# A change to a kernel

A Trainium2 kernel in raw Bass. Each change is traced through the code before it is run; then its result is given, and at the end why.

## The inputs

From the reference program:

~~~python
kernel_name = 'mk_seq_postln_d2_jaxref_r4_39dff5'
~~~

The reference program's inputs, by name, type and shape:

~~~text
L0_attn_x: float32 [2, 2048, 256]
L0_attn_wq: float32 [256, 256]
L0_attn_wk: float32 [64, 256]
L0_attn_wv: float32 [64, 256]
L0_attn_wo: float32 [256, 256]
L0_ffn_router_w: float32 [256, 8]
L0_ffn_router_b: float32 [8]
L0_ffn_w_c_fc: float32 [8, 256, 1024]
L0_ffn_b_c_fc: float32 [8, 1, 1024]
L0_ffn_w_gate: float32 [8, 256, 1024]
L0_ffn_b_gate: float32 [8, 1, 1024]
L0_ffn_w_c_proj: float32 [8, 1024, 256]
L0_ffn_b_c_proj: float32 [8, 1, 256]
L1_attn_wq: float32 [256, 256]
L1_attn_w_down: float32 [256, 128]
L1_attn_wk_up: float32 [128, 256]
L1_attn_wv_up: float32 [128, 256]
L1_attn_wo: float32 [256, 256]
L1_ffn_wqkv: float32 [2, 256, 1536]
L1_ffn_q_scale: float32 [2, 64]
L1_ffn_k_scale: float32 [2, 64]
L1_ffn_wo: float32 [2, 512, 256]
L1_ffn_ln_g: float32 [2, 256]
L1_ffn_ln_b: float32 [2, 256]
L1_ffn_w1: float32 [2, 256, 1364]
L1_ffn_b1: float32 [2, 1364]
L1_ffn_w2: float32 [2, 682, 256]
L1_ffn_b2: float32 [2, 256]
~~~

## The kernel

This version passes the check below. Parts that the changes do not touch are left out, as marked.

~~~python
from contextlib import ExitStack
import numpy as np
import concourse.bass as bass
from concourse import mybir
F32 = mybir.dt.float32
F32R = mybir.dt.float32r
BF16 = mybir.dt.bfloat16
U32 = mybir.dt.uint32
ALU = mybir.AluOpType
ACT = mybir.ActivationFunctionType
AX = mybir.AxisListType.X
ds = bass.ds
P = 128
B, S, D = 2, 2048, 256
TOK = B * S
NT = TOK // P
KC = D // P
CH = 512
CPB = S // CH
SUB = CH // P
NH, HD = 16, 16
GRP = 4
NG = NH // GRP
NIT = B * NG
NKV = 4
VW = 2 * HD
# ... lines 27 to 29 left out
class Semaphores:
# ... lines 31 to 36 left out
    def start(self):
        for s, first in self.new:
            if first:
                self.nc.gpsimd.sem_inc(s, first)
# ... lines 41 to 48 left out
def wait_apart(eng, semaphore, value, fence):
    eng.wait_ge(semaphore, value + 1)
    eng.sem_inc(fence, 1)
def layer0_projections(nc, sem, xT, wqT, wkT, wvT, qh, ql, kh, kl, vs):
    NKD = NKV * HD
    STORES = 2 * KC + 2 + SUB
    with ExitStack() as ctx:
        sb = lambda n, s, t: ctx.enter_context(nc.sbuf_tensor("A_" + n, s, t))
# ... lines 57 to 65 left out
        bank = [ctx.enter_context(nc.psum_tensor(f"A_b{i}", [P, CH], F32)) for i in range(8)]
# ... lines 67 to 69 left out
        fence = sem("A_fence")
        mm_done, hi_done, lo_done, ones_set = sem("A_mm"), sem("A_hi"), sem("A_lo"), sem("A_ones")
# ... lines 72 to 75 left out
        def _(pool):
            for w, src in ((wq, wqT), (wk, wkT), (wv, wvT)):
                pool.dma_start(w[:], src.rearrange("(kc p) n -> p kc n", p=P)).then_inc(w_in, 16)
            with pool.Fori(0, TOK // CH // 2) as pair:
                for u in range(2):
                    wait_apart(pool, x_used, pair * 2 + u + 1, fence)
                    pool.dma_start(x[:, u], xT_v[:, :, ds(pair * (2 * CH) + u * CH, CH)]).then_inc(x_in[u], 16)
        @block.tensor
        def _(pe):
            pe.sem_inc(x_used, 2)
            pe.wait_ge(w_in, 48)
            with pe.Fori(0, TOK // CH // 2) as pair:
                for u in range(2):
# ... lines 89 to 101 left out
                    last.then_inc(mm_done, 1)
                    pe.drain().then_inc(x_used, 1)
        @block.scalar
        def _(act):
            act.wait_ge(ones_set, 2)
            with act.Fori(0, TOK // CH // 2) as pair:
                for u in range(2):
                    n = pair * 2 + u
                    act.wait_ge(mm_done, n + 2)
# ... lines 111 to 120 left out
        def _(dve):
            dve.sem_inc(banks_used, 2)
# ... lines 123 to 152 left out
def attention(nc, sem, tag, nk, qh, ql, kh, kl, vs, mask_qk, mask_kq, ident_bf, ident, m_rows, ot):
    R = 4 * HD
# ... lines 155 to 169 left out
    with ExitStack() as ctx:
        sb = lambda n, s, t: ctx.enter_context(nc.sbuf_tensor(tag + n, s, t))
# ... lines 172 to 192 left out
        m_out, m_in, fence = sem(tag + "m_out"), sem(tag + "m_in"), sem(tag + "fence")
# ... lines 194 to 201 left out
        def _(pool):
            for dst, src in ((mqk, mask_qk), (mkq, mask_kq), (idb, ident_bf)):
                pool.dma_start(dst[:], src).then_inc(c_in, 16)
            pool.dma_start(idf[:], ident).then_inc(c_in, 16)
            def load(i, s):
                for r, (a, c) in enumerate(((qh, kh), (qh, kl), (ql, kh), (ql, kl))):
# ... lines 208 to 210 left out
                    pool.dma_start(ks[s][r * HD:(r + 1) * HD, :, :].bitcast(F32),
                                   c[ds(i * (nk * HD), nk * HD), :].rearrange("(h e) t -> e h t", e=HD)
                                   ).then_inc(q_in[s], 16)
                pool.dma_start(v[s][:], vs[ds(i * S, S), :].rearrange("(kb p) (h e) -> p kb h e", p=P, e=VW)
# ... lines 215 to 217 left out
            with pool.Fori(0, NIT // 2 - 1) as pair:
                for s in range(2):
                    wait_apart(pool, ld_free, pair * 2 + s + 1, fence)
                    load(pair * 2 + s + 2, s)
        @block.sync
        def _(sp):
# ... lines 224 to 229 left out
            def outs(i):
                for c in range(NC4):
                    sp.wait_ge(o_done, i * NC4 + c + 3)
                    sp.dma_start(ot[ds(i * P, P), c * CH:(c + 1) * CH], o[:, c % 2]).then_inc(o_out[c % 2], 16)
# ... lines 234 to 244 left out
        def _(pe):
            def maxima(i, s, a, z):
                for j in range(a, z):
                    qb, kc, w, heads = pieces[j]
# ... lines 249 to 251 left out
                    for n, h in enumerate(heads):
# ... lines 253 to 261 left out
            def weigh(i, s, t):
# ... lines 263 to 268 left out
                for h in range(GRP):
                    last = pe.matmul(po[qc % 2][VW * h:VW * (h + 1), off:CH], v[s][:, kb, h % nk],
# ... lines 271 to 333 left out
        def _(dve):
            def maxima(i, a, z):
                for j in range(a, z):
                    qb, kc, w, heads = pieces[j]
                    dve.wait_ge(s_max, i * NP + j + 2)
                    dve.tensor_reduce(mpart[:, heads[0]:heads[-1] + 1, qb, kc],
                                      pm[j % 2][:, 0:len(heads) * w].rearrange("p (h k) -> p h k", k=w),
# ... lines 341 to 345 left out
            def m_lo(i):
                dve.wait_ge(mh_done, i + 2)
                dve.scalar_tensor_tensor(mlo[:], pm[0][0:GRP * NQ, 0:P], -1.0, mhi[:].bitcast(F32),
                                         ALU.mult, ALU.subtract).then_inc(ml_done, 1)
# ... lines 350 to 363 left out
            dve.sem_inc(max_done, 2)
            dve.sem_inc(o_done, 1)
            dve.sem_inc(pv_done, 2)
# ... lines 367 to 376 left out
                for s in range(2):
                    step(pair * 2 + s, True)
            step(NIT - 2, True)
            step(NIT - 1, False)
E_, HID_E = 8, 1024
TOPK = 2
CAP = int(1.2 * TOPK * S // E_)
ROWS = B * CAP
class Chain:
    def __init__(self, eng, semaphore, per):
        self.eng, self.sem, self.per, self.n, self.base = eng, semaphore, per, 0, 0
    def start(self, i):
        self.base, self.n = i * self.per, 0
    def link(self, ins):
        self.n += 1
        ins.then_inc(self.sem, 1)
# ... lines 393 to 406 stand in the diff
        xnT = sb("xnT", [P, KC, CH], F32)
        st = sb("st", [P, SUB, 6], F32)
        mv = sb("mv", [P, SUB, 2], F32)
        sd = sb("sd", [P, SUB], F32)
        rs = sb("rs", [P, SUB], F32)
        eps = sb("eps", [P, 1], F32)
        idf = sb("idf", [P, P], F32)
        rw = sb("rw", [P, KC, E_], F32)
        rb = sb("rb", [P, E_], F32)
        pb = [ctx.enter_context(nc.psum_tensor(f"{tag}pb{i}", [P, CH], F32)) for i in range(5)]
        w_in, a_in = sem(tag + "w_in", 0), [sem(f"{tag}a_in{u}", 0) for u in range(2)]
        c_ready, mm_done = sem(tag + "c_ready"), sem(tag + "mm_done")
# ... lines 419 to 425 stand in the diff
        def chunks(eng, body):
            with eng.Fori(0, B) as b:
                with eng.Fori(0, CPB // 2) as pair:
                    for u in range(2):
                        body(b * CPB + pair * 2 + u, b, pair, u)
        @block.gpsimd
        def _(pool):
            pool.dma_start(wo[:], woT.rearrange("(kc p) n -> p kc n", p=P)).then_inc(w_in, 16)
            pool.dma_start(idf[:], ident).then_inc(w_in, 16)
            pool.memset(eps[:], EPS).then_inc(eps_set, 1)
            if router:
                pool.dma_start(rw[:], router[0].rearrange("(kc p) n -> p kc n", p=P)).then_inc(w_in, 16)
                pool.dma_start(rb[:], router[1]).then_inc(w_in, 16)
# ... lines 439 to 459 stand in the diff
                    pe.wait_ge(n_done, n + 2)
                    for c in range(KC):
                        for s in range(SUB):
                            last = pe.transpose(pb[2 + c][:, s * P:(s + 1) * P], xn[:, s, c * P:(c + 1) * P], idf[:])
                    last.then_inc(t_done, 1)
                    pe.wait_ge(xt_done, n + 2)
                    for s in range(SUB):
                        for c in range(KC):
                            last = pe.matmul(pb[4][:, s * E_:(s + 1) * E_], xnT[:, c, s * P:(s + 1) * P], rw[:, c],
                                             start=c == 0, stop=c == KC - 1)
                    last.then_inc(lg_done, 1)
            chunks(pe, body)
        @block.scalar
        def _(act):
            act.wait_ge(eps_set, 2)
            def body(n, b, pair, u):
# ... lines 476 to 481 stand in the diff
                    for c in range(KC):
                        last = act.activation(xnT[:, c], pb[2 + c][:], ACT.Copy)
                    last.then_inc(xt_done, 1)
# ... lines 485 to 499 stand in the diff
                                             X[:, ds(n * SUB + 2 * k, 2), :], ALU.add)
                    ch.link(last)
                for s in range(SUB):
                    last = dve.bn_stats(st[:, s], y[:, s])
                ch.link(last)
                dve.sem_inc(fence, 1)
                for s in range(SUB):
                    last = dve.bn_aggr(mv[:, s], st[:, s])
                last.then_inc(var_done, 1)
                dve.wait_ge(sd_done, n + 2)
                ch.link(dve.reciprocal(rs[:], sd[:]))
                dve.wait_ge(x_copied, n + 1)
                if router:
                    dve.wait_ge(t_done, n + 1)
                if xp is not None:
                    dve.wait_ge(st_done, n * (16 * SUB) + 1)
                for s in range(SUB):
                    last = dve.tensor_scalar(xn[:, s], y[:, s], mv[:, s, 0:1], rs[:, s:s + 1], ALU.subtract, ALU.mult)
                    if s == SUB - 1:
                        last.then_inc(n_done, 1)
                    else:
                        ch.link(last)
                if router:
                    dve.wait_ge(lg_done, n + 2)
                    ch.link(dve.tensor_tensor(router[2][:, ds(n * SUB, SUB), :],
                                              pb[4][:, 0:SUB * E_].rearrange("p (s e) -> p s e", e=E_),
                                              rb[:].unsqueeze(1).to_broadcast([P, SUB, E_]), ALU.add))
                ch.end()
            chunks(dve, body)
# ... lines 529 to 541 stand in the diff
    QT = S // P
    SEQ = NK * QT
    with ExitStack() as ctx:
        sb = lambda n, s, t: ctx.enter_context(nc.sbuf_tensor("D_" + n, s, t))
        m8 = sb("m8", [P, NT, 8], F32)
        i8 = sb("i8", [P, NT, 8], U32)
        ixf = sb("ixf", [P, NK, NT], F32)
        oh = sb("oh", [P, B, NK, QT, E_], F32)
        trs = sb("trs", [P, P], F32)
        on = sb("on", [P, P], F32)
        io = sb("io", [P, E_], F32)
        ca = sb("ca", [P, B, SEQ, E_], F32)
        cb = sb("cb", [P, B, SEQ, E_], F32)
        pos = sb("pos", [P, B, SEQ, E_], F32)
        pf = sb("pf", [P, B, NK, QT], F32)
        base = sb("base", [P, B, NK, QT], F32)
        of = sb("of", [P, B, NK, QT], F32)
        g = sb("g", [P, B, NK, QT], F32)
        dif = sb("dif", [P, NT], F32)
        e2 = sb("e2", [P, NT], F32)
        den = sb("den", [P, NT], F32)
        pc = ctx.enter_context(nc.psum_tensor("D_pc", [P, CH], F32))
        pt = ctx.enter_context(nc.psum_tensor("D_pt", [P, CH], F32))
        c_in, dch, oh_done, cum_done = sem("D_c_in", 0), sem("D_dch"), sem("D_oh"), sem("D_cum")
# ... lines 566 to 569 left out
        def _(sp):
            for dst, src in ((trs, tri), (on, ones), (io, iota8)):
# ... lines 572 to 584 left out
        def _(dve):
            n = [0]
            def link(ins):
                n[0] += 1
                ins.then_inc(dch, 1)
                dve.wait_ge(dch, n[0] + 1)
            dve.wait_ge(c_in, 48)
            for t in range(NT):
                last = dve.max(m8[:, t], LG[:, t])
            link(last)
            for t in range(NT):
                last = dve.max_index(i8[:, t], m8[:, t], LG[:, t])
            link(last)
# ... lines 598 to 600 left out
            link(last)
            for b in range(B):
                for k in range(NK):
                    last = dve.tensor_tensor(
                        oh[:, b, k], io[:].unsqueeze(1).to_broadcast([P, QT, E_]),
                        ixf[:, k, b * QT:(b + 1) * QT].unsqueeze(2).to_broadcast([P, QT, E_]), ALU.is_equal)
            last.then_inc(oh_done, 1)
            dve.wait_ge(cum_done, 2)
            tot = pt[:].rearrange("p (b s e) -> p b s e", b=B, e=E_)
            link(dve.memset(ca[:, :, 0:1], 0.0))
            link(dve.tensor_copy(ca[:, :, 1:SEQ], tot[:, :, 0:SEQ - 1]))
            a, c, step = ca, cb, 1
            while step < SEQ:
                dve.tensor_copy(c[:, :, 0:step], a[:, :, 0:step])
                link(dve.tensor_tensor(c[:, :, step:SEQ], a[:, :, step:SEQ], a[:, :, 0:SEQ - step], ALU.add))
                a, c, step = c, a, step * 2
            link(dve.tensor_tensor(pos[:], pc[:].rearrange("p (b s e) -> p b s e", b=B, e=E_), a[:], ALU.add))
            link(dve.tensor_tensor(c[:], pos[:], oh[:].rearrange("p b k t e -> p b (k t) e"), ALU.mult))
            link(dve.tensor_reduce(pf[:].rearrange("p b k t -> p b (k t)"), c[:], AX, ALU.add))
            for b in range(B):
                for k in range(NK):
                    last = dve.tensor_scalar(base[:, b, k], ixf[:, k, b * QT:(b + 1) * QT], float(ROWS),
                                             float(b * CAP - 1), ALU.mult, ALU.add)
            link(last)
            link(dve.tensor_scalar(of[:], pf[:], float(CAP), float(E_ * ROWS), ALU.is_gt, ALU.mult))
            link(dve.tensor_scalar(g[:], pf[:], float(CAP), None, ALU.min))
            link(dve.tensor_tensor(of[:], of[:], pf[:], ALU.add))
# ... lines 628 to 630 left out
            link(dve.tensor_scalar(den[:], e2[:], 1.0, None, ALU.add))
            link(dve.reciprocal(prob[:, 0], den[:]))
            link(dve.tensor_tensor(prob[:, 1], e2[:], prob[:, 0], ALU.mult))
HT = HID_E // P
XT = -(-ROWS // P)
LAST = ROWS - (XT - 1) * P
def experts(nc, sem, X, slot_s, ein, eout, wfc, bfc, wgate, bgate, wproj, bproj, ident):
    chunks = [(t, min(SUB, XT - t)) for t in range(0, XT, SUB)]
    NCH = len(chunks)
# ... lines 640 to 642 left out
    with ExitStack() as ctx:
        sb = lambda n, s, t: ctx.enter_context(nc.sbuf_tensor("E_" + n, s, t))
# ... lines 645 to 663 left out
        fence = sem("E_fence")
# ... lines 665 to 669 left out
        def _(pool):
            for b in range(B):
                for k in range(TOPK):
                    for q in range(S // P):
                        pool.indirect_dma_start(ein, bass.IndirectOffsetOnAxis(slot_s[:, b, k, q:q + 1], 0),
                                                X[:, b * (S // P) + q], None, bounds_check=E_ * ROWS - 1,
                                                oob_is_err=False).then_inc(sent, 16)
            pool.wait_ge(sent, 16 * B * TOPK * (S // P))
            def load(e, s):
# ... lines 679 to 687 left out
                pool.dma_start(bp[:, s], bproj[ds(e, 1), :].to_broadcast([P, D])).then_inc(e_in[s], 16)
            with pool.Fori(0, E_ // 2) as pair:
                for s in range(2):
                    wait_apart(pool, e_used, pair * 2 + s + 1, fence)
                    load(pair * 2 + s, s)
        def every(eng, body):
            with eng.Fori(0, E_ // 2) as pair:
                for s in range(2):
                    e = pair * 2 + s
                    for c, (t, k) in enumerate(chunks):
                        body(pair, e, s, c, t, k, width(t, k), e * NCH + c, (s * NCH + c) % 2)
        @block.tensor
        def _(pe):
            pe.sem_inc(e_used, 2)
            pe.wait_ge(c_in, 16)
            def body(pair, e, s, c, t, k, w, q, par):
# ... lines 704 to 728 left out
                if c == NCH - 1:
                    pe.wait_ge(o_done, q + 2)
                    pe.sem_inc(e_used, 1)
# ... lines 732 to 737 left out
            def body(pair, e, s, c, t, k, w, q, par):
                act.wait_ge(t_done, q + 2)
                for h in range(KC):
                    last = act.activation(xT[:, par, h, 0:w], pT[h][:, 0:w], ACT.Copy)
                last.then_inc(xt_done, 1)
                for ht in range(HT):
                    act.wait_ge(hg_done, q * HT + ht + 2)
                    act.activation(hs[:, ht % 2, 0:w], pH[ht % 2][:, 0:w], ACT.Identity, bias=bf[:, s, ht:ht + 1]
                                   ).then_inc(hs_done, 1)
                    if ht == 0:
                        act.wait_ge(o_mm, q + 1)
                    else:
                        silu(q, ht - 1, w)
                silu(q, HT - 1, w)
            every(act, body)
        @block.vector
        def _(dve):
            dve.sem_inc(z_done, 2)
            dve.sem_inc(a_done, 2)
            def body(pair, e, s, c, t, k, w, q, par):
                for ht in range(HT):
                    dve.wait_ge(hs_done, q * HT + ht + 2)
                    dve.wait_ge(a_done, q * HT + ht + 2)
                    dve.scalar_tensor_tensor(z[:, ht % 2, 0:w], pG[ht % 2][:, 0:w], bg[:, s, ht:ht + 1],
                                             hs[:, ht % 2, 0:w], ALU.add, ALU.mult).then_inc(z_done, 1)
                dve.wait_ge(o_mm, q + 2)
                dve.wait_ge(o_out, e * (16 * (NCH + 1)) + 16 * c + 1)
                for j in range(k):
                    r = min(P, ROWS - (t + j) * P)
                    last = dve.tensor_tensor(ob[0:r, j], pO[j // 2][0:r, j % 2 * D:(j % 2 + 1) * D], bp[0:r, s], ALU.add)
                last.then_inc(o_done, 1)
            every(dve, body)
        @block.sync
        def _(sp):
            sp.dma_start(idf[:], ident).then_inc(c_in, 16)
            def body(pair, e, s, c, t, k, w, q, par):
                sp.wait_ge(o_done, q + 2)
                rows = e * ROWS + t * P
                whole = k if w == k * P else k - 1
                sp.dma_start(eout[ds(rows, whole * P), :].rearrange("(t p) c -> p t c", p=P), ob[:, 0:whole]
                             ).then_inc(o_out, 16)
                if whole < k:
                    sp.dma_start(eout[ds(rows + whole * P, LAST), :], ob[0:LAST, whole]).then_inc(o_out, 16)
            every(sp, body)
            sp.wait_ge(o_out, 16 * (NCH + 1) * E_ + 1)
def combine_and_project(nc, sem, X, eout, slot_g, prob, cos, sin, wq, wqs, wdown, wk, wks, wv, ident,
# ... lines 784 to 786 left out
    RJ = 2 * KC
    PER = 1 + (SUB - 1) + 2 * RJ + 3
    STORES = 2 * RJ + SUB
    with ExitStack() as ctx:
        sb = lambda n, s, t: ctx.enter_context(nc.sbuf_tensor("F_" + n, s, t))
        Y = sb("Y", [P, NT, TOPK, D], F32)
        y = sb("y", [P, SUB, D], F32)
        xn = sb("xn", [P, SUB, D], F32)
# ... lines 795 to 800 left out
        eps = sb("eps", [P, 1], F32)
# ... lines 802 to 806 left out
        si = sb("si", [P, S], F32)
# ... lines 808 to 813 left out
        pb = [ctx.enter_context(nc.psum_tensor(f"F_pb{i}", [P, CH], F32)) for i in range(8)]
        c_in, got, eps_set = sem("F_c_in", 0), sem("F_got", 0), sem("F_eps")
        var_done, sd_done, n_done, x_copied = sem("F_var"), sem("F_sd"), sem("F_n"), sem("F_xc")
        t_done, xt_done, l_done, lat_done = sem("F_t"), sem("F_xt"), sem("F_l"), sem("F_lat")
        r_mm, r_read, r_done, hi_done, lo_done = sem("F_rmm"), sem("F_rr"), sem("F_r"), sem("F_hi"), sem("F_lo")
        v_mm, v_done, stored, dch, fence = sem("F_vmm"), sem("F_v"), sem("F_st"), sem("F_dch"), sem("F_fence")
        sem.start()
        block = ctx.enter_context(nc.Block())
        def chunks(eng, body):
            with eng.Fori(0, B) as b:
                with eng.Fori(0, CPB) as c:
                    body(b * CPB + c, b, c)
        @block.gpsimd
        def _(pool):
            pool.memset(eps[:], EPS).then_inc(eps_set, 1)
            pool.memset(v[:], 1.0).then_inc(eps_set, 1)
# ... lines 830 to 836 left out
        def _(pe):
            pe.wait_ge(c_in, 16 * 9)
            def body(n, b, c):
                pe.wait_ge(n_done, n + 2)
# ... lines 841 to 869 left out
        def _(act):
            act.wait_ge(eps_set, 3)
            def body(n, b, c):
                act.wait_ge(var_done, n + 2)
                act.activation(sd[:], mv[:, :, 1], ACT.Sqrt, bias=eps[:]).then_inc(sd_done, 1)
                act.wait_ge(n_done, n + 2)
                act.activation(X[:, ds(n * SUB, SUB), :], xn[:], ACT.Copy).then_inc(x_copied, 1)
# ... lines 877 to 882 left out
                act.activation(lat[:], pb[2][0:LAT], ACT.Copy).then_inc(lat_done, 1)
# ... lines 884 to 894 left out
        def _(dve):
            ch = Chain(dve, dch, 2 * SUB + 2 + SUB - 1 + RJ - 1)
            dve.wait_ge(c_in, 16 * 9)
            dve.wait_ge(got, 16 * NT * TOPK)
            dve.sem_inc(r_read, 2)
            def body(n, b, c):
# ... lines 901 to 915 left out
                dve.sem_inc(fence, 1)
                for s in range(SUB):
                    last = dve.bn_aggr(mv[:, s], st[:, s])
                last.then_inc(var_done, 1)
# ... lines 920 to 923 left out
                for s in range(SUB):
                    last = dve.tensor_scalar(xn[:, s], y[:, s], mv[:, s, 0:1], rs[:, s:s + 1], ALU.subtract, ALU.mult)
                    if s == SUB - 1:
                        last.then_inc(n_done, 1)
# ... lines 928 to 947 left out
        def _(sp):
            sp.dma_start(idf[:], ident).then_inc(c_in, 16)
# ... lines 950 to 955 left out
            sp.dma_start(si[:], sin).then_inc(c_in, 16)
            vs_v = vs.rearrange("(bb g t) e -> bb t g e", bb=B, g=NG)
            def body(n, b, c):
                sp.wait_ge(lo_done, n + 2)
                for j in range(RJ):
                    for dst, src in (((qh, hi), (ql, lo)) if j < KC else ((kh, hi), (kl, lo))):
                        sp.dma_start(dst[ds(b * D + j % KC * P, P), ds(c * CH, CH)], src[:, j].bitcast(F32)
                                     ).then_inc(stored, 16)
                sp.wait_ge(v_done, n + 2)
                for s in range(SUB):
                    sp.dma_start(vs_v[ds(b, 1), ds(c * CH + s * P, P)].rearrange("o t g e -> (o t) g e"),
                                 v[:, s]).then_inc(stored, 16)
            chunks(sp, body)
            sp.wait_ge(stored, 16 * STORES * (TOK // CH) + 1)
LH, LD = 8, 64
# ... lines 971 to 976 left out
PADS = S + 1
# ... lines 978 to 984 left out
def local_projections(nc, sem, tag, xp, wqkv, tab, scales, ident, qT, kT, ve):
    W2 = 2 * INNER
    NB = 2 * LH
    with ExitStack() as ctx:
        sb = lambda n, s, t: ctx.enter_context(nc.sbuf_tensor(tag + n, s, t))
# ... lines 990 to 995 left out
        R = sb("R", [P, 2, WIN, LD], F32)
# ... lines 997 to 1013 left out
        v_done, stored, dch = sem(tag + "v"), [sem(f"{tag}st{u}") for u in range(2)], sem(tag + "dch")
# ... lines 1015 to 1023 left out
        def _(sp):
            sp.dma_start(w[:], wqkv.rearrange("(kc p) n -> p kc n", p=P)).then_inc(c_in, 16)
            sp.dma_start(tb[:], tab.rearrange("(k w p) d -> p k w d", p=P, w=WIN)).then_inc(c_in, 16)
            sp.dma_start(sc[:].rearrange("p k d -> p (k d)"), scales.to_broadcast([P, 2 * LD])).then_inc(c_in, 16)
            sp.dma_start(idf[:], ident).then_inc(c_in, 16)
            def body(m, b, pair):
                for u in range(2):
                    sp.wait_ge(t_done, m * 2 + u + 1)
                    row = b * PADS + pair * (2 * P) + u * P
                    sp.dma_start(h[:, u, 0:P], xp[ds(row + 1, P), 0:P]).then_inc(h_in[u], 16)
                    sp.dma_start(h[:, u, P:D], xp[ds(row, P), P:D]).then_inc(h_in[u], 16)
                for u in range(2):
                    sp.wait_ge(ev_done, m * 2 + u + 2)
                    col = P + pair * (2 * P) + u * P
                    sp.dma_start(qT[ds(b * INNER, INNER), ds(pair * (2 * P) + u * P, P)].rearrange(
                        "(g p) t -> p g t", p=P), tT[:, u, 0]).then_inc(stored[u], 16)
                    sp.dma_start(kT[ds(b * INNER, INNER), ds(col, P)].rearrange("(g p) t -> p g t", p=P), tT[:, u, 1]
                                 ).then_inc(stored[u], 16)
                    sp.dma_start(ve[ds(b * PADW + col, P), :], v[:, u].rearrange("p h e -> p (h e)")
                                 ).then_inc(stored[u], 16)
# ... lines 1044 to 1077 left out
            def body(m, b, pair):
                for u in range(2):
                    act.wait_ge(t_done, m * 2 + u + 2)
                    act.activation(hT[:, u].rearrange("p k t -> p (k t)"), ph[u][:, 0:D], ACT.Copy).then_inc(ht_done, 1)
                for u in range(2):
                    act.wait_ge(qk_mm, m * 2 + u + 2)
                    act.activation(sq[:, u], pqk[u][:].rearrange("p j c -> p (j c)"), ACT.Square).then_inc(sq_done, 1)
                    act.wait_ge(ss_done, m * 2 + u + 2)
                    act.activation(nr[:, u], ss[:, u], ACT.Sqrt).then_inc(nr_done, 1)
                    act.wait_ge(v_mm, m * 2 + u + 2)
                    act.wait_ge(stored[u], m * (16 * NST) + 1)
                    act.activation(v[:, u, :, 0:LD], pv[u][:].rearrange("p (h e) -> p h e", e=LD), ACT.Copy
                                   ).then_inc(v_done, 1)
                for u in range(2):
                    act.wait_ge(qt_done, m * 2 + u + 2)
                    act.activation(tT[:, u].rearrange("p j g t -> p j (g t)"), pqk[u][:], ACT.Copy).then_inc(ev_done, 1)
# ... lines 1094 to 1097 left out
            def body(m, b, pair):
                for u in range(2):
                    pool.wait_ge(qn_done, m * 2 + u + 2)
                    H = LD // 2
                    for a, z in ((0, H), (H, 0)):
                        last = pool.tensor_tensor(
                            t2[:, u, :, :, a:a + H], qn[:, u, :, :, z:z + H],
                            R[:, :, ds(pair * 2 + u, 1), a:a + H].to_broadcast([P, 2, LH, H]), ALU.mult)
                    last.then_inc(t2_done, 1)
            pairs(pool, body)
        @block.vector
        def _(dve):
# ... lines 1110 to 1119 left out
            ch = Chain(dve, dch, 6)
            def body(m, b, pair):
                ch.start(m)
                for u in range(2):
                    dve.wait_ge(sq_done, m * 2 + u + 2)
                    dve.tensor_reduce(ss[:, u], sq[:, u].rearrange("p (n e) -> p n e", e=LD), AX, ALU.add
                                      ).then_inc(ss_done, 1)
                    dve.wait_ge(nr_done, m * 2 + u + 2)
                    ch.link(dve.tensor_scalar(nr[:, u], nr[:, u], 1e-12, None, ALU.max))
                    ch.link(dve.reciprocal(rn[:, u], nr[:, u]))
                    dve.wait_ge(t2_done, m * 2 + u + 1)
                    dve.tensor_tensor(qn[:, u].rearrange("p j h e -> p (j h) e"),
                                      pqk[u][:].rearrange("p j (h e) -> p (j h) e", e=LD),
                                      rn[:, u].unsqueeze(2).to_broadcast([P, NB, LD]), ALU.mult).then_inc(qn_done, 1)
                    dve.wait_ge(qn_done, m * 2 + u + 2)
                    dve.wait_ge(qt_done, m * 2 + 1)
                    ch.link(dve.tensor_tensor(t1[:, u], qn[:, u],
                                              A[:, :, ds(pair * 2 + u, 1), :].to_broadcast([P, 2, LH, LD]), ALU.mult))
                    dve.wait_ge(t2_done, m * 2 + u + 2)
                    dve.tensor_tensor(t1[:, u], t1[:, u], t2[:, u], ALU.add).then_inc(r_done, 1)
            pairs(dve, body)
def local_attention(nc, sem, tag, qT, kT, ve, wo, masks, ident_bf, ident, X, xp):
# ... lines 1142 to 1144 left out
    with ExitStack() as ctx:
        sb = lambda n, s, t: ctx.enter_context(nc.sbuf_tensor(tag + n, s, t))
# ... lines 1147 to 1154 left out
        cx = sb("cx", [P, LH, LD], F32)
        cT = sb("cT", [P, PAIRS, P], F32)
        xn = sb("xn", [P, 2, D], F32)
# ... lines 1158 to 1166 left out
        t_done, te_done, o_mm, cx_done = sem(tag + "t"), [sem(f"{tag}te{i}") for i in range(2)], sem(tag + "omm"), sem(tag + "cx")
        ct_mm, ct_done, w_mm, x_done = sem(tag + "ctm"), sem(tag + "ct"), sem(tag + "wmm"), sem(tag + "x")
        fence = sem(tag + "fence")
        x_out, xc, dch = [sem(f"{tag}xo{u}") for u in range(2)], sem(tag + "xc"), sem(tag + "dch")
# ... lines 1171 to 1180 left out
        def _(pool):
# ... lines 1182 to 1184 left out
            def body(n, b, win, m, u):
                wait_apart(pool, used, n + 1, fence)
                pool.dma_start(q[:, u], qT[ds(b * INNER, INNER), ds(win * P, P)].rearrange("(g p) t -> p g t", p=P)
                               ).then_inc(in_[u], 16)
                pool.dma_start(k[:, u], kT[ds(b * INNER, INNER), ds(win * P, 2 * P)].rearrange(
                    "(g p) t -> p g t", p=P)).then_inc(in_[u], 16)
                pool.dma_start(v[:, u], ve[ds(b * PADW + win * P, 2 * P), :].rearrange("(s p) e -> p s e", p=P)
                               ).then_inc(in_[u], 16)
            tiles(pool, body)
        @block.tensor
        def _(pe):
            pe.sem_inc(used, 2)
# ... lines 1197 to 1244 left out
        def _(act):
# ... lines 1246 to 1251 left out
            def both(n, m, u, nxt):
# ... lines 1253 to 1261 left out
                act.activation(X[:, ds(n, 1), :], xn[:, u:u + 1], ACT.Copy).then_inc(xc, 1)
            skewed(act, lambda n, m: exps(0, 0), both)
        @block.vector
        def _(dve):
            ch = Chain(dve, dch, 1)
            def maxima(n, u):
# ... lines 1268 to 1270 left out
                dve.tensor_scalar(nm[:, u], mx[:, u], -8.0, None, ALU.mult).then_inc(nm_done, 1)
# ... lines 1272 to 1296 left out
        def _(sp):
            def body(n, b, win, m, u):
                sp.wait_ge(x_done, n + 2)
                sp.dma_start(xp[ds(b * PADS + win * P + 1, P), :], xn[:, u]).then_inc(x_out[u], 16)
# ... lines 1301 to 1303 left out
def gated_unit(nc, sem, tag, xp, lng, lnb, w1, b1a, b1g, w2, b2, ident, X, xp_out, xp_first, out):
    NCK = TOK // CH
    final = out is not None
    with ExitStack() as ctx:
        sb = lambda n, s, t: ctx.enter_context(nc.sbuf_tensor(tag + n, s, t))
# ... lines 1309 to 1331 left out
        eps = sb("eps", [P, 1], F32)
# ... lines 1333 to 1338 left out
        var, sdd, n_done, t_done = sem(tag + "var"), sem(tag + "sdd"), sem(tag + "n"), sem(tag + "t")
        xt_done, ag_mm, gl_done, hid_done = sem(tag + "xt"), sem(tag + "ag"), sem(tag + "gl"), sem(tag + "hid")
        o_mm, y_done, x_done, xc = sem(tag + "omm"), sem(tag + "y"), sem(tag + "x"), sem(tag + "xc")
        var2, sdd2, eps_set = sem(tag + "var2"), sem(tag + "sdd2"), sem(tag + "eps")
        fence = sem(tag + "fence")
        dch, och, x_out = sem(tag + "dch"), sem(tag + "och"), [sem(f"{tag}xo{u}") for u in range(2)]
# ... lines 1345 to 1355 left out
        def chunks(eng, body):
            with eng.Fori(0, B) as b:
                with eng.Fori(0, CPB // 2) as pair:
                    for u in range(2):
                        body(b * CPB + pair * 2 + u, b, pair * 2 + u, b * (CPB // 2) + pair, u)
# ... lines 1361 to 1363 left out
        def _(pool):
            pool.memset(eps[:], EPS).then_inc(eps_set, 1)
# ... lines 1366 to 1370 left out
            def body(n, b, c, m, u):
                wait_apart(pool, n_done, n, fence)
                row = b * PADS + c * CH
                pool.dma_start(h[:, u, :, 0:P], xp[ds(row + 1, CH), 0:P].rearrange("(s p) c -> p s c", p=P)
                               ).then_inc(h_in[u], 16)
                pool.dma_start(h[:, u, :, P:D], xp[ds(row, CH), P:D].rearrange("(s p) c -> p s c", p=P)
                               ).then_inc(h_in[u], 16)
                if final:
                    wait_apart(pool, x_free, n + 1, fence)
                    pool.dma_start(x0[:, u], xp_first[ds(row + 1, CH), :].rearrange("(s p) c -> p s c", p=P)
                                   ).then_inc(x0_in[u], 16)
            chunks(pool, body)
        @block.tensor
        def _(pe):
            pe.wait_ge(c_in, 16 * NC_IN)
            def turn(n):
                pe.wait_ge(n_done, n + 3)
# ... lines 1388 to 1392 left out
            def body(n, m, u, nxt):
                pe.wait_ge(xt_done, n + 2)
                for j in range(FT):
                    pe.wait_ge(hid_done, n * FT + j + 2)
                    r = rows(j)
                    for bank, off in ((pG, HIDF), (pA, 0)):
                        for kc in range(KC):
                            last = pe.matmul(bank[j % 2][0:r, :], W1[:, kc, off + j * P:off + j * P + r], hT[:, u, kc],
                                             start=kc == 0, stop=kc == KC - 1)
                    last.then_inc(ag_mm, 1)
                if nxt:
                    turn(n + 1)
                pe.wait_ge(hid_done, (n + 1) * FT + 3)
                pe.wait_ge(y_done, n + 1)
                for s in range(SUB):
                    for j in range(FT):
                        r = rows(j)
                        last = pe.matmul(pO[s // 2][:, s % 2 * D:(s % 2 + 1) * D], hid[0:r, j, s * P:(s + 1) * P],
                                         W2[0:r, j], start=j == 0, stop=j == FT - 1)
                last.then_inc(o_mm, 1)
            skewed(pe, turn, body)
        @block.scalar
        def _(act):
            act.wait_ge(c_in, 16 * NC_IN)
            act.wait_ge(eps_set, 2)
            def norm(n, u):
                act.wait_ge(var, n + 2)
                act.activation(sd[:], mv[:, :, 1], ACT.Sqrt, bias=eps[:]).then_inc(sdd, 1)
# ... lines 1421 to 1425 left out
            def body(n, m, u, nxt):
                for j in range(FT):
                    r = rows(j)
                    act.wait_ge(ag_mm, n * FT + j + 2)
                    act.wait_ge(hid_done, n * FT + j + 2)
                    act.activation(gl[0:r, j % 2], pG[j % 2][0:r, :], ACT.Gelu, bias=bg[0:r, j:j + 1]
                                   ).then_inc(gl_done, 1)
                if nxt:
                    norm(n + 1, 1 - u)
                if final:
                    act.wait_ge(var2, n + 2)
                    act.activation(sd2[:], mv2[:, :, 1], ACT.Sqrt, bias=eps[:]).then_inc(sdd2, 1)
                else:
                    act.wait_ge(x_done, n + 2)
                    act.activation(X[:, ds(n * SUB, SUB), :], y2[:, u], ACT.Copy).then_inc(xc, 1)
            skewed(act, lambda n: norm(0, 0), body)
        @block.vector
        def _(dve):
            NL, OL = 2, (4 if final else 0)
            cn, co = Chain(dve, dch, NL), Chain(dve, och, OL)
            dve.wait_ge(c_in, 16 * NC_IN)
            dve.sem_inc(n_done, 1)
            if final:
                dve.sem_inc(x_free, 2)
            dve.sem_inc(hid_done, 2)
            def norm(n, m, u):
# ... lines 1452 to 1455 left out
                cn.link(last)
                dve.sem_inc(fence, 1)
# ... lines 1458 to 1461 left out
                cn.link(dve.reciprocal(rs[:], sd[:]))
                dve.wait_ge(t_done, n + 1)
                for s in range(SUB):
                    last = dve.tensor_scalar(hn[:, s], h[:, u, s], mv[:, s, 0:1], rs[:, s:s + 1], ALU.subtract, ALU.mult)
                last.then_inc(n_done, 1)
                cn.end()
            def body(n, m, u, nxt):
                for j in range(FT):
# ... lines 1470 to 1473 left out
                    dve.scalar_tensor_tensor(hid[0:r, j], pA[j % 2][0:r, :], ba[0:r, j:j + 1], gl[0:r, j % 2],
                                             ALU.add, ALU.mult).then_inc(hid_done, 1)
# ... lines 1476 to 1479 left out
                for k in range(2):
                    last = dve.tensor_tensor(y[:, 2 * k:2 * k + 2], pO[k][:].rearrange("p (s c) -> p s c", c=D),
                                             bb[:].unsqueeze(1).to_broadcast([P, 2, D]), ALU.add)
# ... lines 1483 to 1485 left out
                if final:
                    co.link(dve.tensor_tensor(y[:], y[:], X[:, ds(n * SUB, SUB), :], ALU.add))
                    dve.wait_ge(x0_in[u], m * 16 + 16)
                    co.link(dve.tensor_tensor(y[:], y[:], x0[:, u], ALU.add))
                    for s in range(SUB):
                        last = dve.bn_stats(st2[:, s], y[:, s])
                    co.link(last)
                    dve.sem_inc(fence, 1)
# ... lines 1494 to 1497 left out
                    co.link(dve.reciprocal(rs2[:], sd2[:]))
                    for s in range(SUB):
                        last = dve.tensor_scalar(y2[:, u, s], y[:, s], mv2[:, s, 0:1], rs2[:, s:s + 1], ALU.subtract,
                                                 ALU.mult)
                    last.then_inc(x_done, 1)
                    dve.drain().then_inc(x_free, 1)
                else:
                    dve.wait_ge(xc, n + 1)
                    dve.tensor_tensor(y2[:, u], y[:], X[:, ds(n * SUB, SUB), :], ALU.add).then_inc(x_done, 1)
# ... lines 1507 to 1511 left out
        def _(sp):
            def body(n, b, c, m, u):
                sp.wait_ge(x_done, n + 2)
                if final:
                    dst = out[ds(n * CH, CH), :]
                else:
                    dst = xp_out[ds(b * PADS + c * CH + 1, CH), :]
                sp.dma_start(dst.rearrange("(s p) c -> p s c", p=P), y2[:, u]).then_inc(x_out[u], 16)
            chunks(sp, body)
            for u in range(2):
                sp.wait_ge(x_out[u], 16 * (NCK // 2) + 1)
def clear_buffers(nc, sem, ein, xps, kT, ve):
    WIDTH = E_ * ROWS * D // P
    CUT = 8
    with ExitStack() as ctx:
# ... lines 1527 to 1534 left out
        def _(sp):
            sp.wait_ge(zeroed, 2)
            flat = ein.rearrange("r c -> (r c)").rearrange("(p w) -> p w", p=P)
            n = 0
            for i in range(CUT):
                sp.dma_start(flat[:, i * (WIDTH // CUT):(i + 1) * (WIDTH // CUT)], z[:]).then_inc(cleared, 16)
                n += 1
            for b in range(B):
                for xp in xps:
                    sp.dma_start(xp[b * PADS:b * PADS + 1, :], z[0:1, 0:D]).then_inc(cleared, 16)
                    n += 1
                sp.dma_start(ve[b * PADW:b * PADW + P, :], z[:, 0:LH * VE]).then_inc(cleared, 16)
                sp.dma_start(kT[b * INNER:(b + 1) * INNER, 0:P].rearrange("(g p) t -> p g t", p=P),
                             z[:, 0:PAIRS * P].rearrange("p (g t) -> p g t", g=PAIRS)).then_inc(cleared, 16)
                n += 2
            sp.wait_ge(cleared, 16 * n + 1)
def build(nc, d, out):
    with ExitStack() as ctx:
# ... lines 1553 to 1558 stand in the diff
        slot_g = keep("slot_g", [P, B, TOPK, S // P], U32)
        prob = keep("prob", [P, TOPK, NT])
        ein, eout = scratch("ein", (E_ * ROWS, D)), scratch("eout", (E_ * ROWS, D))
        xp = [scratch(f"xp{i}", (B * PADS, D)) for i in range(3)]
        lqT, lkT = scratch("lqT", (B * INNER, S)), scratch("lkT", (B * INNER, PADW))
        lve = scratch("lve", (B * PADW, LH * VE))
        m_rows = scratch("m_rows", (2, GRP * S))
        ot = scratch("ot", (NIT * P, S))
        clear_buffers(nc, sem, ein, xp, lkT, lve)
        qh, ql = scratch("qh0", (B * D, S)), scratch("ql0", (B * D, S))
        kh, kl = scratch("kh0", (B * NKV * HD, S)), scratch("kl0", (B * NKV * HD, S))
# ... lines 1570 to 1576 stand in the diff
                d["ident"])
        qh1, ql1 = scratch("qh1", (B * D, S)), scratch("ql1", (B * D, S))
        kh1, kl1 = scratch("kh1", (B * D, S)), scratch("kl1", (B * D, S))
        vs1 = scratch("vs1", (NIT * S, GRP * VW))
        combine_and_project(nc, sem, X, eout, slot_g, prob, d["rope_cos"], d["rope_sin"], d["a1_wq"], d["a1_wqs"],
                            d["a1_wd"], d["a1_wk"], d["a1_wks"], d["a1_wv"], d["ident"], qh1, ql1, kh1, kl1, vs1)
# ... lines 1583 to 1589 stand in the diff
                              d[f"l{l}_scales"], d["ident"], lqT, lkT, lve)
            local_attention(nc, sem, f"J{l}_", lqT, lkT, lve, d[f"l{l}_wo"], d["windows"], d["ident_bf"], d["ident"],
                            X, xp[1])
            gated_unit(nc, sem, f"K{l}_", xp[1], d[f"l{l}_lng"], d[f"l{l}_lnb"], d[f"l{l}_w1"], d[f"l{l}_b1a"],
                       d[f"l{l}_b1g"], d[f"l{l}_w2"], d[f"l{l}_b2"], d["ident"], X, xp[2] if l == 0 else None,
                       xp[0], out if l else None)
def shape_constants():
    c = {}
    i = np.arange(P)
    c["ident"] = np.eye(P, dtype=np.float32)
    c["ones"] = np.ones((P, P), np.float32)
    c["tri"] = (i[:, None] <= i[None, :]).astype(np.float32)
    c["iota8"] = np.tile(np.arange(E_, dtype=np.float32), (P, 1))
    page = i // PAGE
    bf = mybir.dt.np(BF16)
    c["ident_bf"] = np.eye(P).astype(bf)
    causal = np.where(i[None, :] > i[:, None], NEG, 0.0)
# ... lines 1607 to 1609 left out
    before = np.where(i[None, :] < i[:, None], NEG, 0.0)
    c["windows"] = np.concatenate([np.concatenate([before if t % WIN else np.full((P, P), NEG), causal], 1)
                                   for t in range(NT)]).astype(bf)
    inv = 1.0 / 10000.0 ** (np.arange(0, HD, 2, dtype=np.float32) / HD)
    ang = np.outer(np.arange(S, dtype=np.float32), inv)
    pair = i % HD // 2
# ... lines 1616 to 1619 left out
    freq = np.arange(S, dtype=np.float32)[:, None] * (1.0 / 10000.0 ** (half / LD)).astype(np.float32)[None, :]
    freq = np.concatenate([freq, freq], -1)
    base = (half + np.float32(0.4 * LD)) / np.float32(1.4 * LD)
    power = (np.arange(S, dtype=np.float32) - S // 2) / np.float32(P // 2)
# ... lines 1624 to 1629 left out
def laid_out(v):
# ... lines 1631 to 1635 left out
    cols = lambda w: w.reshape(-1, P).T
    d["router_w"] = a["L0_ffn_router_w"]
    d["router_b"] = np.broadcast_to(a["L0_ffn_router_b"], (P, E_))
# ... lines 1639 to 1648 left out
    d["a1_wd"], d["a1_wv"], d["a1_wo"] = a["L1_attn_w_down"], a["L1_attn_wv_up"], a["L1_attn_wo"]
    for l in range(2):
# ... lines 1651 to 1653 left out
        d[f"l{l}_lng"], d[f"l{l}_lnb"] = cols(g("ln_g")), cols(g("ln_b"))
        b1 = np.zeros((2, FT * P), np.float32)
        b1[:, :HIDF] = g("b1").reshape(2, HIDF)
        d[f"l{l}_b1a"], d[f"l{l}_b1g"] = cols(b1[0]), cols(b1[1])
        d[f"l{l}_b2"] = g("b2").reshape(1, D)
    return d
def kernel(**inputs):
# ... lines 1661 to 1669 left out
    return r.results[0]["out_0"].reshape(B, S, D)
~~~

## The check

Each version is built for the chip and then run in the instruction-level simulator with its race detector on. The run must end, and the outputs must be finite and agree with the reference within bounds. A version can fail by a data race, a semaphore race, a deadlock, NaN or inf, wrong values, a read of memory that it has not written, or a refusal by the build. The simulator fills memory that was never written with NaN and refuses most reads of bytes that still belong to an earlier tile. The race detector takes semaphore waits and drains, with what follows from them, as order. Queue order serves between TensorE's matmuls and transposes, except in the row-tile case below; on another engine it does not order a compute instruction's write after an earlier compute instruction's read, whatever the distance. It also counts as data races, when nothing orders them, two engines on one PSUM bank and 32-partition quadrant, reads included; two matmuls from different row tiles of one tiling mode into one bank and quadrant; and two Pool instructions in which different Q7 cores both read or both write the same 16 partitions, the cores being counted from each operand's start partition. A wait on an engine's compute instruction covers its earlier compute instructions. Most reads of SBUF or PSUM bytes last written under another tensor's name are refused, padding included.

## Change 1, to the kernel above

~~~diff
--- before.py
+++ after.py
@@ -393,14 +393,14 @@
         self.eng.wait_ge(self.sem, self.base + self.n + 1)
     def end(self):
         assert self.n == self.per, self.n
-def attention_output(nc, sem, tag, ot, woT, x_src, X, ident, router, xp):
-    NLN = 2 + 1 + 2 + SUB
+def attention_output(nc, sem, tag, ot, woT, x_src, X, ident, router, xp, inverse):
     with ExitStack() as ctx:
         sb = lambda n, s, t: ctx.enter_context(nc.sbuf_tensor(tag + n, s, t))
         num = sb("num", [P, 2, KC, CH], F32)
         den = sb("den", [P, 2, KC, CH], F32)
-        rec = sb("rec", [P, KC, CH], F32)
-        cx = sb("cx", [P, KC, CH], F32)
+        sums = sb("sums", [P, CH], F32)
+        inv = sb("inv", [P, CH], F32)
+        cx = sb("cx", [P, 2, KC, CH], F32)
         wo = sb("wo", [P, KC, D], F32)
         y = sb("y", [P, SUB, D], F32)
         xn = sb("xn", [P, SUB, D], F32)
@@ -419,7 +419,7 @@
         var_done, sd_done, n_done = sem(tag + "var"), sem(tag + "sd"), sem(tag + "n_done")
         t_done, xt_done, lg_done, lg_out = sem(tag + "t"), sem(tag + "xt"), sem(tag + "lg"), sem(tag + "lgo")
         x_copied, st_done, dch, fence = sem(tag + "xc"), sem(tag + "st"), sem(tag + "dch"), sem(tag + "fence")
-        eps_set = sem(tag + "eps")
+        eps_set, sums_in, inv_done, inv_out = sem(tag + "eps"), sem(tag + "si", 0), sem(tag + "id"), sem(tag + "io")
         sem.start()
         block = ctx.enter_context(nc.Block())
         wcount = 2 + (2 if router else 0) + (1 if x_src is not None else 0)
@@ -439,21 +439,19 @@
             if x_src is not None:
                 pool.dma_start(X[:], x_src.rearrange("(t p) c -> p t c", p=P)).then_inc(w_in, 16)
             def body(n, b, pair, u):
-                wait_apart(pool, c_ready, n, fence)
-                for m in range(KC):
-                    o = ot[ds(b * (NH * VW) + m * (NH * VW // KC), NH * VW // KC),
-                           ds(pair * (2 * CH) + u * CH, CH)].rearrange("(h r) t -> h r t", r=VW)
-                    pool.dma_start(num[:, u, m], o[:, 0:HD]).then_inc(a_in[u], 16)
-                    pool.dma_start(den[:, u, m], o[:, HD:VW]).then_inc(a_in[u], 16)
+                wait_apart(pool, a_in[u], b * (CPB // 2 * 64) + pair * 64 + 63, fence)
+                wait_apart(pool, mm_done, n, fence)
+                pool.tensor_tensor(cx[:, u], num[:, u], den[:, u], ALU.mult).then_inc(c_ready, 1)
             chunks(pool, body)
         @block.tensor
         def _(pe):
             pe.wait_ge(w_in, wcount * 16)
             def body(n, b, pair, u):
-                pe.wait_ge(c_ready, n + 3)
+                pe.wait_ge(c_ready, n + 2)
+                pe.wait_ge(var_done, n + 1)
                 for s in range(SUB):
                     for c in range(KC):
-                        last = pe.matmul(pb[s // 2][:, s % 2 * D:(s % 2 + 1) * D], cx[:, c, s * P:(s + 1) * P],
+                        last = pe.matmul(pb[s // 2][:, s % 2 * D:(s % 2 + 1) * D], cx[:, u, c, s * P:(s + 1) * P],
                                          wo[:, c], start=c == 0, stop=c == KC - 1)
                 last.then_inc(mm_done, 1)
                 if router:
@@ -476,6 +474,10 @@
                 act.wait_ge(var_done, n + 2)
                 act.activation(sd[:], mv[:, :, 1], ACT.Sqrt, bias=eps[:]).then_inc(sd_done, 1)
                 act.wait_ge(n_done, n + 2)
+                if xp is not None:
+                    for s in range(SUB):
+                        act.dma_start(xp[ds(b * (S + 1) + pair * (2 * CH) + u * CH + s * P + 1, P), :], xn[:, s]
+                                      ).then_inc(st_done, 16)
                 act.activation(X[:, ds(n * SUB, SUB), :], xn[:], ACT.Copy).then_inc(x_copied, 1)
                 if router:
                     act.wait_ge(t_done, n + 2)
@@ -485,15 +487,12 @@
             chunks(act, body)
         @block.vector
         def _(dve):
-            ch = Chain(dve, dch, 5 + SUB - 1 + (1 if router else 0))
+            ch = Chain(dve, dch, 4 + SUB - 1 + (1 if router else 0))
+            dve.wait_ge(sums_in, 16)
+            dve.reciprocal(inv[:], sums[:]).then_inc(inv_done, 1)
             dve.wait_ge(w_in, wcount * 16)
-            dve.sem_inc(c_ready, 1)
             def body(n, b, pair, u):
                 ch.start(n)
-                dve.wait_ge(a_in[u], b * (CPB // 2 * 64) + pair * 64 + 64)
-                dve.wait_ge(mm_done, n + 1)
-                ch.link(dve.reciprocal(rec[:], den[:, u]))
-                dve.tensor_tensor(cx[:], num[:, u], rec[:], ALU.mult).then_inc(c_ready, 1)
                 dve.wait_ge(mm_done, n + 2)
                 for k in range(2):
                     last = dve.tensor_tensor(y[:, 2 * k:2 * k + 2], pb[k][:].rearrange("p (s c) -> p s c", c=D),
@@ -529,13 +528,22 @@
             dve.wait_ge(x_copied, TOK // CH + 1)
         @block.sync
         def _(sp):
+            def body(n, b, pair, u):
+                sp.wait_ge(c_ready, n)
+                for m in range(KC):
+                    cols = ds(pair * (2 * CH) + u * CH, CH)
+                    o = ot[ds(b * (NH * VW) + m * (NH * VW // KC), NH * VW // KC), cols].rearrange(
+                        "(h r) t -> h r t", r=VW)
+                    sp.dma_start(num[:, u, m], o[:, 0:HD]).then_inc(a_in[u], 16)
+                    sp.dma_start(den[:, u, m], inverse[ds(b * NH + m * (NH // KC), NH // KC), cols].unsqueeze(1)
+                                 .to_broadcast([NH // KC, HD, CH])).then_inc(a_in[u], 16)
+            heads = ot.rearrange("(g r) t -> g r t", r=VW)[:, HD]
+            sp.dma_start(sums[:], heads.rearrange("g (q t) -> g q t", t=CH)).then_inc(sums_in, 16)
+            sp.wait_ge(inv_done, 2)
+            sp.dma_start(inverse.rearrange("g (q t) -> g q t", t=CH), inv[:]).then_inc(inv_out, 16)
+            sp.wait_ge(inv_out, 17)
+            chunks(sp, body)
             if xp is not None:
-                def body(n, b, pair, u):
-                    sp.wait_ge(n_done, n + 2)
-                    for s in range(SUB):
-                        sp.dma_start(xp[ds(b * (S + 1) + pair * (2 * CH) + u * CH + s * P + 1, P), :], xn[:, s]
-                                     ).then_inc(st_done, 16)
-                chunks(sp, body)
                 sp.wait_ge(st_done, 16 * SUB * (TOK // CH) + 1)
 def route(nc, sem, LG, tri, iota8, ones, slot_s, slot_g, prob):
     NK = TOPK
@@ -1553,6 +1561,7 @@
         sem = Semaphores(nc)
         keep = lambda n, s, t=F32: ctx.enter_context(nc.sbuf_tensor(n, s, t))
         scratch = lambda n, s: nc.dram_tensor(n, s, F32).ap()
+        inverse = scratch("inverse", (B * NH, S))
         X = keep("X", [P, NT, D])
         LG = keep("LG", [P, NT, E_])
         slot_s = keep("slot_s", [P, B, TOPK, S // P], U32)
@@ -1570,7 +1579,8 @@
         vs = scratch("vs0", (NIT * S, VW))
         layer0_projections(nc, sem, d["xT"], d["a0_wqT"], d["a0_wkT"], d["a0_wvT"], qh, ql, kh, kl, vs)
         attention(nc, sem, "B_", 1, qh, ql, kh, kl, vs, d["causal"], d["causalT"], d["ident_bf"], d["ident"], m_rows, ot)
-        attention_output(nc, sem, "C_", ot, d["a0_woT"], d["x"], X, d["ident"], (d["router_w"], d["router_b"], LG), None)
+        attention_output(nc, sem, "C_", ot, d["a0_woT"], d["x"], X, d["ident"], (d["router_w"], d["router_b"], LG), None,
+                         inverse)
         sem.clear()
         route(nc, sem, LG, d["tri"], d["iota8"], d["ones"], slot_s, slot_g, prob)
         experts(nc, sem, X, slot_s, ein, eout, d["w_fc"], d["b_fc"], d["w_gate"], d["b_gate"], d["w_proj"], d["b_proj"],
@@ -1583,7 +1593,7 @@
         sem.clear()
         attention(nc, sem, "G_", GRP, qh1, ql1, kh1, kl1, vs1, d["paged"], d["pagedT"], d["ident_bf"], d["ident"],
                   m_rows, ot)
-        attention_output(nc, sem, "H_", ot, d["a1_wo"], None, X, d["ident"], None, xp[0])
+        attention_output(nc, sem, "H_", ot, d["a1_wo"], None, X, d["ident"], None, xp[0], inverse)
         for l in range(2):
             sem.clear()
             local_projections(nc, sem, f"I{l}_", xp[0] if l == 0 else xp[2], d[f"l{l}_wqkv"], d["xpos"],
~~~

### Trace

1. Hunks in order.
 - Signature gains `inverse`. `rec` goes, `sums` and `inv` ([128,512]) arrive, and `cx` is doubled.
 - Semaphores `sums_in` (start 0), `inv_done` and `inv_out` (start 1) are added.
 - The Pool body now multiplies `num` by `den` into `cx[:, u]`, where before it loaded them.
 - PE waits `c_ready` n+2 and `var_done` n+1, and reads `cx[:, u, c, ...]`.
 - ACT issues the `xp` stores.
 - DVE computes `inv` once and loses its two per-chunk instructions; the chain constant goes from 5 to 4.
 - SP loads the sums, stores `inverse`, then loads `num`/`den` per chunk.
 - `build` adds DRAM `inverse` [32,2048] and passes it twice.

2. Shapes of the sums. `ot` has NIT*P = 1024 rows; with r=32 there are 32 groups. `[:, HD]` gives [32,2048], and the split gives [32,4,512], which is 128 rows of 512 for `sums`. The old code already paired `num[:, u, m]` [128,512] with `o[:, 0:HD]` [8,16,512], so this element pairing is accepted. Partition is 4g+q on the load and again on the store of `inv`, so `inverse[g, q*512+t]` is the reciprocal of head g's sum.

3. Is `den` the right head? For b=1, m=1 the numerator rows start at 512+256 = 768, so g=24. The inverse rows start at 16+8 = 24. Each is repeated over 16 rows, and partition h*16+r matches the numerator. The old code read rows HD..31 of each head as denominators. Their being equal depends on the ones columns of `vs`; `pool.memset(v[:], 1.0)` shows this for layer 1, while layer 0's fill is in left-out lines. `ones_set` there points the same way.

4. Write before read of `inv` and `inverse`. SP's load raises `sums_in` to 16 and DVE waits 16. The reciprocal moves `inv_done` from 1 to 2 and SP waits 2. The store moves `inv_out` from 1 to 17 and SP waits 17 before any chunk load. The Trainium skill's DMA page says only a completion wait orders a dependent DMA, and `sp.wait_ge(inv_out, 17)` is that wait. The source repeats elements and the destination does not, which is allowed.

5. SP loads against the Pool reads. `c_ready` starts at 1 and rises once per chunk. At n=0 SP waits ≥0, at n=1 ≥1: both go. At n=2 it waits ≥2, so chunk 0's multiply has completed, the last reader of slot 0. At n=7 it waits ≥7, meaning chunks 0..5 are done, and slot 1 was last read by chunk 5. The zero threshold at n=0 is new among the printed loop waits, which are all at least 1; semantically it is simply met. The Trainium skill does not say that a zero wait is illegal.

6. `a_in[u]`: four DMAs make 64 per visit. The Pool waits are 64, 128, 192 and 256 for the four visits of each u (b*128+pair*64+64). Can two visits share the count in flight? The next visit to u is issued only after the multiply that waited for the previous 64, so no.

7. `cx` slots. Pool at n waits `mm_done` ≥ n+1, so matmuls through n-1 are complete. Slot u was last read at n-2. PE waits `c_ready` ≥ n+2, so multiply n is complete. Both operands and the output are SBUF fp32 starting at partition 0, legal on Pool, and each Q7 core stays on its own partitions. Cycle check: Pool n needs mm n-1, which needs multiply n-1 and var n-2; DVE n-2 needs mm n-2. The counts only point backwards.

8. PSUM. `pb[0]` and `pb[1]` are overwritten by mm n; DVE reads them in the y adds of n-1. Formerly the c_ready signal from DVE ordered that. Now `pe.wait_ge(var_done, n + 1)` requires bn_aggr of n-1, which follows both adds. For n=0 it is met by the start value. In the router form, `pb[4]` for chunk n is written after `n_done` n+2, which covers DVE's logits read of n-1. `pb[2]` and `pb[3]` still go through `xt_done`.

9. Did the removed, linked `rec` reciprocal order anything else on DVE? The last tensor_scalar of n-1 reads `y[:, 3]`, `mv` and `rs` and carries only `n_done`. In H_ there is no router link afterwards, and PE's chain reaches only var n-1. So `y` writes of chunk n could overtake that read. The k=0 add writes `y[:, 0:2]`, whose readers s=0 and s=1 were linked. Then `ch.link(last)` is indented inside `for k in range(2)`, so its wait comes before the k=1 add. A wait on a compute instruction covers the engine's earlier compute instructions, so the s=3 read is finished before `y[:, 2:4]` is written. That link saves it.

10. Chain count: two adds, one bn_stats, one reciprocal, three tensor_scalars = 7 = 4+SUB-1; with the router 8. The old total had one more, the reciprocal. `ch.end()` holds. `st`, `mv` and `rs` are rewritten only after those links.

11. ACT stores. They follow `act.wait_ge(n_done, n + 2)`, which covers all four writes of `xn`. DVE rewrites `xn` for n only after `st_done` ≥ 64n+1, that is all 4n stores, and after `x_copied`. Thus stores of two chunks never share the count. The final SP wait is 16*4*8+1 = 513. Plain DMAs are legal from ACT, and the addresses equal the removed SP ones.

12. Reuse of `inverse` in H_. C_'s reads all completed before Pool's multiplies, through `a_in`; SP then rewrites it in a later block, with whole phases between. Space grows by 4 KiB per partition in a phase whose printed tensors are far below the limit. `NLN` has no printed reader. The three added semaphores per phase are few.

13. Weighing. No printed line leaves an access unordered. The riskiest new access is DVE's overwrite of `y[:, 2:4]` after losing the reciprocal link, closed by the `ch.link(last)` inside the k loop; next is the PSUM rewrite, closed by `var_done`. What remains is the zero threshold on SP and the left-out ones of layer 0. The forecast is a pass.

Verdict before the run: it passes the check (chance of passing: 82 in 100).

### Result

The version passed the check.

## Why change 1 passed

A near version failed with a data race:

~~~text
PsumBankConflict: PSUM bank conflict (core 0): PE WRITE(H_pb0) and the earlier DVE READ(H_pb0) both use PSUM bank 0, partitions 0-31, and nothing orders them: the earlier instruction is DVE instruction #3171 and engine PE is only synchronized with DVE instructions through #3170.
Prior Instruction I-20322 : DVE TensorTensor out=[dt.float32@H_y_set:[[1024, 128], [1, 512]]] in=[dt.float32@H_pb0_set:[[512, 128], [1, 512]], dt.float32@X_set:R[DVE_tmp_20329][[8192, 128], [1, 512]]] op=AluOpType.add  update:S[H_dch]++1
[cut]
~~~

From that version to this one:

~~~diff
--- before.py
+++ after.py
@@ -449,4 +449,5 @@
             def body(n, b, pair, u):
                 pe.wait_ge(c_ready, n + 2)
+                pe.wait_ge(var_done, n + 1)
                 for s in range(SUB):
                     for c in range(KC):
~~~

The easiest place to break was PSUM reuse. PE's matmuls for chunk n overwrite `pb[0]` and `pb[1]`, which DVE read in the y adds of chunk n-1. Before the change, DVE itself raised `c_ready` after those adds, so PE's wait on `c_ready` covered them. Now Pool raises `c_ready`, and Pool waits only on `a_in[u]` and `mm_done`, neither of which DVE's adds feed.

`pe.wait_ge(var_done, n + 1)` restores the order. `var_done` starts at 1, so the wait demands the `bn_aggr` of chunk n-1, and a wait on an engine's compute instruction covers its earlier compute instructions, the adds included.

The near version lacks exactly that line. Its message names a PE write of `H_pb0` against a DVE `TensorTensor` add reading `H_pb0` with `S[H_dch]++1`, which is the k=0 add linked by `ch.link(last)`. PE was synchronised with DVE only through #3170, one short of #3171. The rule, two engines on one bank and 32-partition quadrant unordered, stands in the check and in the Trainium skill's PSUM page, where such an overlap raises `PSUM_COLLISION` on the chip.

The near version's failure is in H_, which has no router. In C_, PE's wait on `n_done` for chunk n-1 likely covers the adds already.

The trace in hindsight. The forecast was right. Step 8 decided it: it named the lost order from DVE's `c_ready` and the `var_done` wait that replaces it. Step 9 is sound on `y`: the link inside the k loop orders the s=3 read before the k=1 add.

Step 10's count is right: the items sum to 7, and 4+SUB-1 is 7. 

Step 3 rested on left-out lines for the equality of layer 0's denominator rows; the pass settles that doubt for the simulator, as it does step 5's zero threshold. Step 12 formed no space total; the build accepted it.

To carry over. When a change moves a semaphore's increment to another engine, list every earlier instruction of the old engine that the wait also covered, PSUM reads above all, and find what still orders each one that conflicts with the waiting engine's later accesses, as the `var_done` wait does here.
